# A change to a kernel

A Trainium2 kernel in raw Bass. Each change is traced through the code before it is run; then its result is given, and at the end why.

## The inputs

From the reference program:

~~~python
kernel_name = 'mk_xattn_ffn_d1_seqx_r4_0ca18f'
~~~

The reference program's inputs, by name, type and shape:

~~~text
x: float32 [16, 128, 1024]
ctx_4096: float32 [16, 128, 1024]
L0_xattn_Wq: float32 [512, 128]
L0_xattn_Wk: float32 [512, 128]
L0_xattn_Wv: float32 [512, 128]
L0_xattn_Wo: float32 [128, 512]
L0_xattn_bo: float32 [128]
L0_xattn_g: float32 [1, 128, 1]
L0_ffn_Wq: float32 [64, 1024]
L0_ffn_Wr: float32 [48, 64]
L0_ffn_aux_keys: float32 [256, 64]
L0_ffn_aux_values: float32 [256, 1024]
L0_ffn_Wvd: float32 [64, 1024]
L0_ffn_Wvu: float32 [1024, 64]
L0_ffn_Wu1: float32 [256, 1024]
L0_ffn_bu1: float32 [256]
L0_ffn_Wu2: float32 [1, 256]
L0_ffn_bu2: float32 [1]
L0_ffn_gate_w1: float32 []
L0_ffn_gate_bias: float32 []
L0_ffn_log_rel: float32 [256]
~~~

## The kernel

This version passes the check below. Parts that the changes do not touch are left out, as marked.

~~~python
import concourse.bass as bass
from concourse import mybir
from contextlib import ExitStack
F32 = mybir.dt.float32
F32R = mybir.dt.float32r
ALU = mybir.AluOpType
ACT = mybir.ActivationFunctionType
AX = mybir.AxisListType.X
P = 128
B = 16
C = 128
N = 1024
H, DH = 8, 64
HD = H * DH
T = HD // P
J = N // P
HALF = N // 2
PAIR = 2 * H
EARLY = 8
YB = 4
HX = 3
BY_VECTOR = 4
BLK = 32
QUAD = P // BLK
MOVED = 16 * QUAD * QUAD
BY_BLOCKS = (0, 1)
BY_PE = tuple(i for i in range(4) if i not in BY_BLOCKS)
OUT_ORDER = BY_PE + BY_BLOCKS
RESIDUAL_BY_VECTOR = B - 3
LN_EPS = 1e-5
NORM_FLOOR = 1e-24
BOT, RDIM, NSLOT, TOPK, VB = 64, 48, 256, 8, 64
UH = N // 4
UQ = UH + BOT
NEG = -3.0e38
TAU_LOW, TAU_HIGH, EARLY_EXIT = 0.5, 2.0, 0.05
def wait(engine, sem, value):
    if value > 0:
        engine.wait_ge(sem, value)
def place(h):
    return (h % 2) * (H // 2) + h // 2
def turned_by_pe(b, i):
    return len(BY_PE) * b + sum(t <= i for t in BY_PE)
def attention_ffn_kernel(nc, x, x_cols, ctx_rows, ctx_cols, WqT_raw, WkT_raw, Wv_rows, WoT_rows, bo_row, g_row, Wuq_cols,
# ... lines 45 to 47 left out
    with ctx:
        def sb(name, shape, dt=F32, scope=ctx):
            return scope.enter_context(nc.sbuf_tensor(name, shape, dt))
        def sem(name):
            return ctx.enter_context(nc.semaphore(name))
        X = sb("x_all", [P, B, N])
# ... lines 54 to 60 left out
        VV = sb("VV", [P, NSLOT // P, P])
# ... lines 62 to 105 left out
        U = sb("U", [P, H, C], scope=att)
        att.close()
        q_turned = nc.dram_tensor("q_turned", (2, P, QUAD, T * P), F32, kind="Internal").ap()
        o_turned = nc.dram_tensor("o_turned", (B, P, N), F32, kind="Internal").ap()
# ... lines 110 to 121 left out
        Wuq_in = sb("Wuq_in", [P, J, UQ], scope=ffn)
# ... lines 123 to 160 left out
        def ps(name, shape):
            return ctx.enter_context(nc.psum_tensor(name, shape, F32))
# ... lines 163 to 168 left out
        def k_psum(b, i):
            return q_slot if b == 0 and i % 2 else k_slot
        def unit_psum(b):
            return k_slot[:, b % 2 * HALF:(b % 2 + 1) * HALF]
        def early_step(b, i):
            return 4 * (b - B - 1) + i
# ... lines 175 to 177 left out
        def score_psum(b):
            return turn[:, b * HALF:(b + 1) * HALF] if b < 2 else small[b % 2]
        def query_psum(b):
            return q_slot[:, b % 2 * HALF:b % 2 * HALF + P]
        def last_parts(b):
            return [slice(0, HALF), slice(HALF, N)] if b == B - 1 else [slice(0, N)]
        logtotal_psum = gm[:, HALF - 1:HALF]
        colsum_psum = k_slot[:, HALF:HALF + UQ]
# ... lines 186 to 229 left out
        k_moved = [sem(f"k_moved{k}") for k in range(2)]
# ... lines 231 to 237 left out
        q_prod = sem("q_prod")
# ... lines 239 to 283 left out
        colsum_prod = sem("colsum_prod")
        wuq_centred = sem("wuq_centred")
# ... lines 286 to 320 left out
        PERIODS = B + 3
        TABLES, FFN_DMAS = 3, 4
        def has(b):
            return 0 <= b < B
        def moved(b):
            return MOVED * b - MOVED // 2 if b else 0
        @block.sync
        def _(sp):
            def load_ctx(b):
                wait(sp, ctx_hi_done, b)
                wait(sp, ctx_lo_done, b)
                sp.dma_start(ctx_in[:, :], ctx_rows[b]).then_inc(ctx_loaded, 16)
            def load_ctxT(b):
                wait(sp, g_prod, 2 * (b - 1))
                sp.dma_start(ctxT[:, b % 2, :, :], ctx_cols[b]).then_inc(ctxT_in[b % 2], 16)
            def load_x(b):
                sp.dma_start(X[:, b, :], x[b]).then_inc(x_in[b % 2], 16)
            def move_k(b, half):
                sp.wait_ge(k_T, 4 * b + 2 * half + 2)
                wait(sp, g_prod, 2 * (b - 1) + half + 1)
                for q in range(QUAD):
                    for a in range(QUAD // 2 if b == 0 or (b, half) == (B - 1, 1) else QUAD):
                        sp.dma_start(ekT[q * BLK:(q + 1) * BLK, 2 * half:2 * half + 2, a, :],
                                     kt[a * BLK:(a + 1) * BLK, 2 * half:2 * half + 2,
                                        q * J * BLK:(q + 1) * J * BLK]).then_inc(k_moved[half], 16)
            def q_out(b):
                sp.wait_ge(q_blocks, 2 * b + 2)
                wait(sp, q_back, 16 * QUAD * (b - 1))
                sp.dma_start(q_turned[b % 2].rearrange("p q x -> p (q x)"),
                             qt[:, :, :].rearrange("p i x -> p (i x)")).then_inc(q_written, 16)
            def load_hx(n):
                wait(sp, hT_lo_done, n - HX + 1)
                sp.dma_start(hx[:, n % HX, :], x_cols[n]).then_inc(hx_in[n % HX], 16)
            def load_ho(n):
                wait(sp, h_added, n - 1)
                sp.wait_ge(o_stored[n % 2], 16 * (n // 2 + 1))
                sp.dma_start(ho[:, n % 2, :], o_turned[n]).then_inc(ho_in[n % 2], 16)
            def ffn_tables():
                sp.wait_ge(wuq_lo, 1)
                sp.dma_start(bu1[:, :], bu1_row.broadcast_to([P, UH])).then_inc(bu1_in, 16)
                sp.wait_ge(q_prod, 4 * B)
                load_ho(1)
                load_hx(2)
                sp.wait_ge(q_prod, 4 * B)
                sp.wait_ge(g_prod, 2 * B)
                sp.wait_ge(m_prod, B)
                for src, dst in ((Wu2_row.broadcast_to([P, UH]), Wu2[:, :]),
                                 (bu2_row.broadcast_to([P, 1]), bu2[:, :]),
                                 (gate_w_row.broadcast_to([P, 1]), gate_w[:, :]),
                                 (gate_b_row.broadcast_to([P, 1]), gate_b[:, :])):
                    sp.dma_start(dst, src).then_inc(ffn_in, 16)
                sp.dma_start(WvuT_in[:, :], WvuT_raw).then_inc(wvu_in, 16)
            sp.dma_start(WkT_in, WkT_raw).then_inc(k_weights_in, 16)
            load_ctx(0)
            load_x(0)
            sp.dma_start(WqT_in, WqT_raw).then_inc(q_weights_in, 16)
            sp.dma_start(Wv_in, Wv_rows).then_inc(head_weights_in, 16)
            sp.dma_start(WoT_in, WoT_rows).then_inc(head_weights_in, 16)
            load_ctxT(0)
            load_ctx(1)
            load_x(1)
            sp.dma_start(ident[:, :], identity).then_inc(ident_in, 16)
            sp.dma_start(bo_bc[:, :], bo_row.broadcast_to([P, C])).then_inc(side_in, 16)
            sp.dma_start(g_bc[:, :], g_row.broadcast_to([P, C])).then_inc(side_in, 16)
            load_ctxT(1)
            for b in range(B + 1):
                if 2 <= b + 1 < B:
                    load_x(b + 1)
                if 2 <= b < B:
                    load_ctxT(b)
                if has(b):
                    move_k(b, 0)
                if b == B:
                    for half in range(2):
                        sp.wait_ge(k_moved[half], moved(B))
                    load_hx(0)
                    load_ho(0)
                    load_hx(1)
                if has(b - 1):
                    q_out(b - 1)
                if 2 <= b + 2 < B:
                    load_ctx(b + 2)
                if has(b):
                    move_k(b, 1)
                if b == B:
                    ffn_tables()
            for n in range(2, B):
                if n > 2:
                    load_hx(n)
                load_ho(n)
            for b in range(B - BY_VECTOR):
                sp.wait_ge(y_ready, b + 1)
                sp.dma_start(out[b], y_out[:, b % YB, :]).then_inc(out_stored[b % YB], 16)
            parts = 0
# ... lines 415 to 422 left out
        def _(pe):
            def product(dst, lhs, rhs):
                nc.tensor.matmul(dst, lhs[0], rhs[0], start=True, stop=False)
                nc.tensor.matmul(dst, lhs[1], rhs[0], start=False, stop=False)
                return nc.tensor.matmul(dst, lhs[0], rhs[1], start=False, stop=True)
            def k_tile(b, i):
                pe.wait_ge(ctx_lo_done, b + 1)
                wait(pe, k_exp, 4 * b + i - (4 * b + i <= 4))
                for n in range(2):
                    cols = slice(n * HALF, (n + 1) * HALF)
                    last = product(k_psum(b, i)[:, cols], [w[:, i * P:(i + 1) * P] for w in WkT],
                                   [ctx_hi[:, b % 2, cols], ctx_lo[:, b % 2, cols]])
                last.then_inc(k_prod, 1)
            def q_pair(b, i):
                pe.wait_ge(x_split, b + 1)
                wait(pe, q_sub, 4 * b + i)
                for n in range(2):
                    rows = slice((2 * i + n) * P, (2 * i + n + 1) * P)
                    last = product(q_slot[:, n * HALF:(n + 1) * HALF],
                                   [xn_hi[:, b % 2, rows], xn_lo[:, b % 2, rows]], [w[:, :] for w in WqT])
                last.then_inc(q_prod, 1)
            def q_turn(b, i):
                pe.wait_ge(q_mul, 4 * b + i + 1)
                for t in range(T):
                    for n in range(2):
                        last = nc.tensor.transpose(turn[:, (2 * t + n) * P:(2 * t + n + 1) * P],
                                                   qs_sb[:, i % 2, n * HALF + t * P:n * HALF + (t + 1) * P],
                                                   ident[:, :])
                last.then_inc(q_T, 1)
            def g_part(b, half, js):
                if js[0] == 0:
                    pe.wait_ge(k_moved[half], moved(b + 1))
                    if b == 0:
                        pe.wait_ge(k_moved_first[half], MOVED // 2)
# ... lines 457 to 465 left out
            def m_product(b):
                pe.wait_ge(g_copied, b + 1)
                for h in range(H):
                    r = DH * (h % 2)
                    last = nc.tensor.matmul(gm[r:r + DH, (h // 2) * C:(h // 2 + 1) * C],
                                            g_sb[:, h * DH:(h + 1) * DH], U[:, place(h), :], start=True, stop=True)
                last.then_inc(m_prod, 1)
# ... lines 473 to 493 left out
            def o_turn(b):
                pe.wait_ge(o_final, b + 1)
                for j in range(J):
                    if j // 2 in BY_BLOCKS:
                        cols = turn[:, 0:QUAD * P].rearrange("p (m a x) -> p a m x", m=QUAD, a=QUAD)[:, j, :, :]
                    else:
                        cols = turn[:, j * P:(j + 1) * P]
                    last = nc.tensor.transpose(cols, o_sb[:, b % 2, j, :], ident[:, :])
                last.then_inc(o_T, 1)
            def head_products():
                pe.wait_ge(head_weights_in, 16 * 2)
                for h in range(H):
                    r = DH * (h % 2)
                    last = nc.tensor.matmul(turn[:, place(h) * C:(place(h) + 1) * C], Wv_in[r:r + DH, h // 2, :],
                                            WoT_in[r:r + DH, h // 2, :], start=True, stop=True)
                last.then_inc(u_prod, 1)
            def value_products(s):
                pe.wait_ge(values_in, 16 * 2)
                for j in range(J):
                    last = nc.tensor.matmul(ob[:, s * VB:(s + 1) * VB], valuesT[:, j, s * P:(s + 1) * P],
                                            WvdT[:, j, :], start=(j == 0), stop=(j == J - 1))
                last.then_inc(vv_prod, 1)
            def router_product():
                pe.wait_ge(table_in, 16 * TABLES)
                nc.tensor.matmul(ob[0:RDIM, NSLOT:2 * NSLOT], WrT, keysT, start=True, stop=True).then_inc(rk_prod, 1)
            def score_product():
                pe.wait_ge(vv_copied, 1)
                pe.wait_ge(rk_copied, 1)
                nc.tensor.matmul(ob[0:BOT, 0:NSLOT], Wr_in, rkT, start=True, stop=True).then_inc(b1_prod, 1)
            def column_sums():
                pe.wait_ge(k_exp, 4 * B)
                pe.wait_ge(wuq_in, 16)
                for j in range(J):
                    last = nc.tensor.matmul(colsum_psum, ones[:, :], Wuq_in[:, j, :], start=(j == 0), stop=(j == J - 1))
                last.then_inc(colsum_prod, 1)
            def hidden_products(b, k):
                pe.wait_ge(hT_hi_done, b + 1)
# ... lines 531 to 539 left out
            def query_transpose(b, k):
                if b == 0:
                    pe.wait_ge(q_sub, 4 * B)
                    pe.wait_ge(query_ones, 1)
                pe.wait_ge(rows_copied, b + 1)
                wait(pe, query_done, b - 1)
                nc.tensor.transpose(query_psum(b), q_rows[:, k, :], ident[:, :]).then_inc(rows_T, 1)
            def score(b):
                pe.wait_ge(query_done, b + 1)
                if b >= 4:
                    pe.wait_ge(masked, b - 1)
                nc.tensor.matmul(score_psum(b), query[:, b, :], scoreB[:, :], start=True, stop=True).then_inc(scores, 1)
            def hidden_step(b):
                if b == 0:
                    pe.wait_ge(wuq_hi, 1)
                    pe.wait_ge(wuq_lo, 1)
                if b == EARLY + 5:
                    pe.wait_ge(logsum_done, 1)
                    pe.wait_ge(mt_copied, B)
                    nc.tensor.matmul(logtotal_psum, ones[:, :], logsum[:, :], start=True, stop=True).then_inc(logtotal, 1)
                if b < B:
                    hidden_products(b, b % 2)
                if b > 0:
                    query_transpose(b - 1, (b - 1) % 2)
                if b == B - 2:
                    pe.wait_ge(log_rel_in, 16 * 2)
                    pe.wait_ge(x1_done, B)
                    for n in range(2):
                        score(n)
                if b == B - 1:
                    pe.wait_ge(normv_step, 1)
                    pe.wait_ge(o_copied, 2 * B)
                    for n in range(2, 4):
                        score(n)
            used = []
            def take_turn(user, b, i=0):
                if used:
                    copied, n = used.pop()
                    pe.wait_ge(copied, n)
                if user is q_turn:
                    used.append((q_copied, turned_by_pe(b, i)))
                elif b < RESIDUAL_BY_VECTOR:
                    used.append((o_back, b + 1))
                else:
                    used.append((x1_done, b + 1))
            pe.wait_ge(k_weights, 2)
            for b in range(PERIODS):
                p, o, e = b - 1, b - 2, b - 3
                for i in range(4):
                    if has(b):
                        k_tile(b, i)
                    if b == 1 and i == 0:
                        value_products(0)
                    if b == 1 and i == 1:
                        value_products(1)
                        router_product()
                    qb, qi = (p, i - 2) if i >= 2 else (o, i + 2)
                    if has(qb) and qi in BY_PE:
                        if qb == 0 and qi == BY_PE[0]:
                            pe.wait_ge(u_done, 1)
                            pe.wait_ge(ident_in, 16)
                        take_turn(q_turn, qb, qi)
                        q_turn(qb, qi)
                    if has(p):
                        if p == 0 and i == 0:
                            pe.wait_ge(q_weights, 2)
                            pe.wait_ge(k_exp, 4)
# ... lines 607 to 611 left out
                        if i == 3:
                            m_product(p)
                    if b == B + 1 and i > 0:
                        hidden_step(early_step(b, i))
                    if has(o):
                        o_pair(o, i)
                    if has(p) and i == 2:
                        g_part(p, 1, range(0, 8))
                    if has(e) and i == 2:
                        take_turn(o_turn, e)
                        o_turn(e)
                    if b == 0 and i == 3:
                        head_products()
                    if b == 1 and i == 2:
                        score_product()
                    if b == B and i == 1:
                        column_sums()
                    if early_step(b, i) >= 0 and (b > B + 1 or i == 0):
                        hidden_step(early_step(b, i))
            for b in range(EARLY, B + 1):
                hidden_step(b)
            def w_transpose(b, k):
                pe.wait_ge(w_done, b + 1)
                wait(pe, wT_copied, b)
                for s in range(NSLOT // P):
                    last = nc.tensor.transpose(w_psum[:, s * C:(s + 1) * C], w_sb[:, k, s * P:(s + 1) * P],
                                               ident[:, :])
                last.then_inc(w_T, 1)
            def z_product(b, k):
                pe.wait_ge(wT_copied, b + 1)
                if b == 0:
                    pe.wait_ge(masked, 2)
                wait(pe, z_split, b)
                for s in range(NSLOT // P):
                    last = nc.tensor.matmul(z_psum, VV[:, s, :], wT[:, k, s, :], start=(s == 0),
                                            stop=(s == NSLOT // P - 1))
                last.then_inc(z_prod, 1)
# ... lines 649 to 674 left out
        def _(act):
            def ctx_high(b):
                act.wait_ge(ctx_loaded, 16 * (b + 1))
                wait(act, k_prod, 4 * (b - 1))
                nc.scalar.copy(ctx_hi[:, b % 2, :], ctx_in[:, :]).then_inc(ctx_hi_done, 1)
            def x_layernorm(b):
                act.wait_ge(x_rstd, b + 1)
                act.wait_ge(x_nb, b + 1)
                wait(act, x_split, b)
                nc.scalar.activation(xn[:, :], X[:, b, :], ACT.Identity, bias=nb[:, :],
                                     scale=rstd[:, :]).then_inc(x_norm, 1)
            def x_high(b):
                act.wait_ge(x_norm, b + 1)
                wait(act, q_prod, 4 * (b - 1))
                nc.scalar.copy(xn_hi[:, b % 2, :], xn[:, :]).then_inc(x_hi, 1)
            def k_exponential(b, i):
                act.wait_ge(k_max, 4 * b + i + 1)
                wait(act, k_T, 4 * b + i - 1)
                wait(act, krec_done, b - 1)
                nc.scalar.activation(ek[:, i % 2, :], k_psum(b, i)[:, :], ACT.Exp, bias=nkm[:, i:i + 1],
                                     accum_out=ksum[:, b % 2, i:i + 1]).then_inc(k_exp, 1)
            def g_copy(b):
                act.wait_ge(g_prod, 2 * (b + 1))
                wait(act, m_prod, b)
                nc.scalar.copy(g_sb[:, :], gm[:, :]).then_inc(g_copied, 1)
            def q_exponential(b, i):
                act.wait_ge(q_sub, 4 * b + i + 1)
                nc.scalar.activation(qs_sb[:, i % 2, :], qs_sb[:, i % 2, :], ACT.Exp).then_inc(q_exp, 1)
            def q_copy(b, i):
                act.wait_ge(q_T, turned_by_pe(b, i))
                wait(act, o_prod, 4 * (b - 1) + OUT_ORDER.index(i) + 1)
                nc.scalar.copy(q_hd[:, i, :], turn[:, :]).then_inc(q_copied, 1)
            def q_in(b):
# ... lines 708 to 713 left out
                for q in range(QUAD):
                    nc.scalar.dma_start(q_hd[q * BLK:(q + 1) * BLK, 0:2, :].rearrange("r i (a x) -> r (i a) x", a=2),
                                 q_turned[b % 2, :, q, :].rearrange("(a r) x -> r a x", a=QUAD)).then_inc(q_back, 16)
            def move_last():
                act.wait_ge(k_T, 4 * B)
                act.wait_ge(g_prod, 2 * (B - 1))
                for q in range(QUAD):
                    for a in range(QUAD // 2, QUAD):
                        nc.scalar.dma_start(ekT[q * BLK:(q + 1) * BLK, 2:4, a, :],
                                            kt[a * BLK:(a + 1) * BLK, 2:4, q * J * BLK:(q + 1) * J * BLK]).then_inc(k_moved[1], 16)
            def o_copy(b, half):
                act.wait_ge(o_prod, 4 * b + 2 * (half + 1))
# ... lines 726 to 733 left out
            def o_square(b, half):
                act.wait_ge(o_copied, 2 * b + half + 1)
                wait(act, rn_pow, b)
                wait(act, l2_sum, 2 * b + half)
                first = 2 * OUT_ORDER[2 * half]
                for j in range(first, first + 4):
                    last = nc.scalar.activation(junk[:, j % 4, :], o_sb[:, b % 2, j, :], ACT.Square,
                                                accum_out=l2[:, j:j + 1])
                last.then_inc(l2_sum, 1)
            def o_scale(b):
                act.wait_ge(o_T, b + 1)
                act.wait_ge(o_stored[b % 2], 16 * (b // 2 + 1))
                wait(act, nm2_done, b - 1)
                nc.scalar.activation(o_sb[:, b % 2, :, :].rearrange("p j c -> p (j c)"), turn[:, :], ACT.Copy,
                                     accum_out=osum[:, b % 2:b % 2 + 1]).then_inc(o_back, 1)
            def o_store(b):
                act.wait_ge(o_final, b + 1)
                nc.scalar.dma_start(o_turned[b], o_sb[:, b % 2, :, :].rearrange("p j c -> p (j c)")).then_inc(
                    o_stored[b % 2], 16)
            def square_sum(b):
                act.wait_ge(x1_done, b + 1)
                act.wait_ge(nm2_done, b + 1)
                wait(act, ve2_done, b)
                nc.scalar.activation(o_sb[:, b % 2, :, :].rearrange("p j c -> p (j c)"), X[:, b, :], ACT.Square,
                                     bias=nm2[:, b % 2:b % 2 + 1], accum_out=ssq[:, :]).then_inc(ssq_done, 1)
            def mt_scale(b):
                act.wait_ge(m_prod, b + 1)
                act.wait_ge(krec_done, b + 1)
                wait(act, o_prod, 4 * (b - 1))
                for t in range(T):
                    last = nc.scalar.mul(mt_sb[:, b % 2, t, :], gm[:, t * C:(t + 1) * C], krec[:, t:t + 1])
                last.then_inc(mt_copied, 1)
            def hidden_sum(b):
                act.wait_ge(nb2_done, b + 1)
                act.wait_ge(one_rstd2_done, b + 1)
                nc.scalar.activation(X[:, b, :], X[:, b, :], ACT.Identity, bias=nb2[:, b, :],
                                     scale=one_rstd2[:, b, :]).then_inc(y_done, 1)
            def hT_high(b, k):
                act.wait_ge(h_added, b + 1)
                wait(act, units_prod, b - 1)
                nc.scalar.copy(hT[0][:, k, :, :], hx[:, b % HX, :].rearrange("p (j c) -> p j c", j=J)).then_inc(hT_hi_done, 1)
            def unit_gelu(b, k):
                act.wait_ge(units_biased, b + 1)
                nc.scalar.activation(units[:, k, :], units[:, k, :], ACT.Gelu_apprx_tanh).then_inc(gelu_done, 1)
            def unit_sum(b, k):
                act.wait_ge(gelu_weighted, b + 1)
                nc.scalar.activation(units[:, k, :], units[:, k, :], ACT.Identity,
                                     accum_out=learned[:, b, :]).then_inc(learned_done, 1)
            def hidden_step(b):
                if b + 1 < B:
                    hT_high(b + 1, (b + 1) % 2)
                if has(b - 1):
                    unit_gelu(b - 1, (b - 1) % 2)
                if has(b):
                    hidden_sum(b)
                if b == EARLY + 3:
                    act.wait_ge(varh_step, 2)
                    nc.scalar.activation(logv[:, :], varh[:, :], ACT.Ln, bias=ones[:, 0:1]).then_inc(logv_done, 1)
                if 0 < b < B:
                    unit_sum(b - 1, (b - 1) % 2)
# ... lines 794 to 806 left out
            for b in range(PERIODS):
                p, o, e = b - 1, b - 2, b - 3
                for i in range(4):
                    if i == 0 and has(o):
                        mt_scale(o)
                    if b == B + 1 and i == 0:
                        act.wait_ge(q_prod, 4 * B)
                        hT_high(0, 0)
                    if i == 0 and has(e):
                        o_copy(e, 1)
                    if i == 2 and has(o):
                        o_copy(o, 0)
                    if i == 1 and has(o):
                        q_in(o)
                    qb, qi = (p, i - 1) if i else (o, 3)
                    if has(qb):
                        q_exponential(qb, qi)
                    qb, qi = (p, i - 2) if i >= 2 else (o, i + 2)
                    if has(qb) and qi in BY_PE:
                        q_copy(qb, qi)
                    if b == B and i == 0:
                        act.wait_ge(k_prod, 4 * B)
                        act.wait_ge(ctx_lo_done, B)
                        nc.scalar.dma_start(Wuq_in[:, :, :], Wuq_cols).then_inc(wuq_in, 16)
                    if b == B and i == 0:
                        move_last()
                    if 0 < b < B:
                        k_exponential(b, i)
                    if i == 1 and 0 < b and has(b + 1):
                        ctx_high(b + 1)
                    if i == 0 and has(e):
                        o_square(e, 1)
                    if i == 3 and has(o):
                        o_square(o, 0)
                    if i == 3 and 0 <= e < RESIDUAL_BY_VECTOR:
                        o_scale(e)
                    if i == 1 and 0 < b < B:
                        x_layernorm(b)
                    if i == 1 and 0 <= e - 1 < RESIDUAL_BY_VECTOR:
                        square_sum(e - 1)
                    if b == B and i == 3:
                        act.wait_ge(wuq_centred, 1)
                        nc.scalar.copy(WuqT[0][:, :, :], Wuq_in[:, :, :]).then_inc(wuq_hi, 1)
                    if i == 2:
                        if has(e):
                            o_store(e)
                        if has(p):
                            g_copy(p)
                        if 0 < b < B:
                            x_high(b)
                    if b == 1 and i == 0:
                        act.wait_ge(u_prod, 1)
                        nc.scalar.mul(U[:, :, :].rearrange("p h c -> p (h c)"), turn[:, :],
                                      float(DH) ** -0.5).then_inc(u_done, 1)
                    if b == 1 and i == 1:
                        act.wait_ge(vv_prod, NSLOT // P)
# ... lines 863 to 878 left out
            def softmax_exp(b, k):
                act.wait_ge(logits_ready, b + 1)
                wait(act, w_T, b - 1)
                nc.scalar.activation(w_sb[:, k, :], logits[:, k, :], ACT.Exp, bias=nlmax[:, k:k + 1],
                                     accum_out=wsum[:, b, :]).then_inc(w_done, 1)
            def wT_copy(b, k):
                act.wait_ge(w_T, b + 1)
                wait(act, z_prod, b - 1)
                nc.scalar.copy(wT[:, k, :, :].rearrange("p s c -> p (s c)"), w_psum).then_inc(wT_copied, 1)
            def zT_copy(b, k):
                act.wait_ge(z_prod, b + 1)
                wait(act, f_prod, b - 1)
                nc.scalar.copy(zT[:, k, :], z_psum).then_inc(z_copied, 1)
            def f_scale(b, k):
                act.wait_ge(oscale_done, b // 2 + 1)
                act.wait_ge(f_prod, b + 1)
                wait(act, out_stored[b % YB], 16 * (b // YB))
                nc.scalar.mul(y_out[:, b % YB, :], slot[k][:, :], oscale[:, b, :]).then_inc(f_scaled, 1)
# ... lines 897 to 916 left out
        def _(pool):
            def ctx_low(b):
                pool.wait_ge(ctx_hi_done, b + 1)
                nc.gpsimd.tensor_tensor(ctx_lo[:, b % 2, :], ctx_in[:, :], ctx_hi[:, b % 2, :].bitcast(F32),
                                        ALU.subtract).then_inc(ctx_lo_done, 1)
            def rstd_pow(b):
                pool.wait_ge(x_mv, b + 1)
                wait(pool, x_norm, b)
                nc.gpsimd.tensor_scalar(ve[:, :], mv1[:, b, 1:2], LN_EPS, None, ALU.add).then_inc(x_ve, 1)
                pool.wait_ge(x_ve, b + 1)
                nc.gpsimd.tensor_tensor(rstd[:, :], ve[:, :], half_neg[:, 0:1], ALU.pow).then_inc(x_rstd, 1)
                if b > 0:
                    pool.wait_ge(x_rstd, b + 1)
                    nc.gpsimd.tensor_tensor(mr[:, :], mv1[:, b, 0:1], rstd[:, :], ALU.mult).then_inc(x_mr, 1)
                    pool.wait_ge(x_mr, b)
                    nc.gpsimd.tensor_scalar(nb[:, :], mr[:, :], -1.0, None, ALU.mult).then_inc(x_nb, 1)
            def x_low(b):
                pool.wait_ge(x_hi, b + 1)
                nc.gpsimd.tensor_tensor(xn_lo[:, b % 2, :], xn[:, :], xn_hi[:, b % 2, :].bitcast(F32),
                                        ALU.subtract).then_inc(x_split, 1)
            def q_scale(b, i):
                pool.wait_ge(q_rec, 4 * b + i + 1)
                e = qs_sb[:, i % 2, :].rearrange("p (m d) -> p m d", d=DH)
                nc.gpsimd.tensor_tensor(e, e, qrec[:, i % 2, :].unsqueeze(2).broadcast_to([P, PAIR, DH]),
                                        ALU.mult).then_inc(q_mul, 1)
            def mt_bias(b):
                pool.wait_ge(mt_copied, b + 1)
                pool.wait_ge(bo_halved, 1)
                nc.gpsimd.tensor_tensor(mt_sb[:, b % 2, 0, :], mt_sb[:, b % 2, 0, :], bo_bc[:, :],
                                        ALU.add).then_inc(mt_biased, 1)
            def norm_scale(b):
                pool.wait_ge(l2_sum, 2 * (b + 1))
                nc.gpsimd.tensor_scalar(l2c[:, :], l2[:, :], NORM_FLOOR, None, ALU.max).then_inc(l2_clamped, 1)
                pool.wait_ge(l2_clamped, b + 1)
                nc.gpsimd.tensor_tensor(rn[:, :], l2c[:, :], half_neg[:, 0:J], ALU.pow).then_inc(rn_pow, 1)
                pool.wait_ge(rn_pow, b + 1)
                nc.gpsimd.tensor_tensor(o_sb[:, b % 2, :, :], o_sb[:, b % 2, :, :],
                                        rn[:, :].unsqueeze(2).broadcast_to([P, J, C]), ALU.mult).then_inc(o_scaled, 1)
                pool.wait_ge(o_scaled, b + 1)
                pool.wait_ge(g_scaled, 1)
                nc.gpsimd.tensor_tensor(o_sb[:, b % 2, :, :], o_sb[:, b % 2, :, :],
                                        g_bc[:, :].unsqueeze(1).broadcast_to([P, J, C]), ALU.mult).then_inc(o_final, 1)
            def residual(b):
                pool.wait_ge(o_back, b + 1)
                nc.gpsimd.tensor_tensor(X[:, b, :], X[:, b, :], o_sb[:, b % 2, :, :].rearrange("p j c -> p (j c)"),
                                        ALU.add).then_inc(x1_done, 1)
                nc.gpsimd.tensor_scalar(mv2[:, b, 0:1], osum[:, b % 2:b % 2 + 1], 1.0 / N, mv1[:, b, 0:1], ALU.mult,
                                        ALU.add).then_inc(mean2_done, 1)
                pool.wait_ge(mean2_done, b + 1)
                wait(pool, ssq_done, b - 1)
                nc.gpsimd.tensor_scalar(nm2[:, b % 2:b % 2 + 1], mv2[:, b, 0:1], -1.0, None,
                                        ALU.mult).then_inc(nm2_done, 1)
            def rstd2_pow(b):
                if b < RESIDUAL_BY_VECTOR:
                    pool.wait_ge(ssq_done, b + 1)
                    nc.gpsimd.tensor_scalar(mv2[:, b, 1:2], ssq[:, :], 1.0 / N, None, ALU.mult).then_inc(mv2_done, 1)
                pool.wait_ge(mv2_done, b + 1)
                nc.gpsimd.tensor_scalar(ve2[:, :], mv2[:, b, 1:2], LN_EPS, None, ALU.add).then_inc(ve2_done, 1)
                pool.wait_ge(ve2_done, b + 1)
                nc.gpsimd.tensor_tensor(rstd2[:, b, :], ve2[:, :], half_neg[:, 0:1], ALU.pow).then_inc(rstd2_done, 1)
                pool.wait_ge(rstd2_done, b + 1)
                nc.gpsimd.tensor_tensor(mr2[:, :], mv2[:, b, 0:1], rstd2[:, b, :], ALU.mult).then_inc(mr2_done, 1)
                pool.wait_ge(mr2_done, b + 1)
                nc.gpsimd.tensor_scalar(nb2[:, b, :], mr2[:, :], -1.0, None, ALU.mult).then_inc(nb2_done, 1)
                nc.gpsimd.tensor_scalar(one_rstd2[:, b, :], rstd2[:, b, :], 1.0, None, ALU.add).then_inc(one_rstd2_done, 1)
            def h_add(b):
                pool.wait_ge(hx_in[b % HX], 16 * (b // HX + 1))
                pool.wait_ge(ho_in[b % 2], 16 * (b // 2 + 1))
                nc.gpsimd.tensor_tensor(hx[:, b % HX, :], hx[:, b % HX, :], ho[:, b % 2, :], ALU.add).then_inc(h_added, 1)
            nc.gpsimd.memset(half_neg[:, :], -0.5).then_inc(consts, 1)
            nc.gpsimd.memset(ones[:, :], 1.0).then_inc(consts, 1)
# ... lines 988 to 990 left out
            def move_k(half):
                pool.wait_ge(k_T, 2 * half + 2)
                for q in range(QUAD):
                    for a in range(QUAD // 2, QUAD):
                        nc.gpsimd.dma_start(ekT[q * BLK:(q + 1) * BLK, 2 * half:2 * half + 2, a, :],
                                            kt[a * BLK:(a + 1) * BLK, 2 * half:2 * half + 2,
                                               q * J * BLK:(q + 1) * J * BLK]).then_inc(k_moved_first[half], 16)
# ... lines 998 to 1009 left out
            for b in range(PERIODS):
                p, o, e = b - 1, b - 2, b - 3
                for i in range(4):
# ... lines 1013 to 1016 left out
                    if i == 3 and 0 < b < B:
                        x_low(b)
                    qb, qi = (p, i - 1) if i else (o, 3)
                    if has(qb):
                        q_scale(qb, qi)
                    if i == 2 and b > 0 and has(b + 1):
                        ctx_low(b + 1)
                    if i == 0 and 0 < b < B:
                        rstd_pow(b)
                    if i == 2 and has(e - 1) and e - 1 >= RESIDUAL_BY_VECTOR:
                        rstd2_pow(e - 1)
                    if i == 3 and 0 <= e - 1 < RESIDUAL_BY_VECTOR:
                        rstd2_pow(e - 1)
                    if i == 1 and has(e):
                        norm_scale(e)
                    if b == B and i == 3:
                        for half in range(2):
                            pool.wait_ge(k_moved[half], moved(B))
                        h_add(0)
                    if b == B + 1 and i == 0:
                        h_add(1)
                    if early_step(b, i) == 0:
                        pool.wait_ge(q_prod, 4 * B)
                        nc.gpsimd.memset(q_rows[:, :, BOT:P], 1.0).then_inc(query_ones, 1)
                    if early_step(b, i) >= 0:
                        h_add(early_step(b, i) + 2)
            rstd2_pow(B - 1)
            def output_scale(b):
                pool.wait_ge(wrec_done, b // 2 + 1)
                pool.wait_ge(gate_done, 1)
                nc.gpsimd.tensor_tensor(oscale[:, b:b + 2, :], wrec[:, b:b + 2, :], gate[:, b:b + 2, :],
                                        ALU.mult).then_inc(oscale_done, 1)
            for b in range(EARLY, B):
                if b + 2 < B:
# ... lines 1051 to 1056 left out
            for b in range(B - BY_VECTOR):
# ... lines 1058 to 1061 left out
                nc.gpsimd.tensor_tensor(y_out[:, b % YB, :], y_out[:, b % YB, :], X[:, b, :],
                                        ALU.add).then_inc(y_ready, 1)
            output_scale(B - 2)
        @block.vector
        def _(dve):
            V = nc.vector
            def x_statistics(b):
                dve.wait_ge(x_in[b % 2], 16 * (b // 2 + 1))
                for s in range(2):
                    V.bn_stats(st1[:, 6 * s:6 * s + 6], X[:, b, s * HALF:(s + 1) * HALF]).then_inc(x_stats, 1)
                dve.wait_ge(x_stats, 2 * (b + 1))
                wait(dve, x_nb, b)
                wait(dve, x_rstd, b)
                V.bn_aggr(mv1[:, b, :], st1[:, :]).then_inc(x_mv, 1)
            def x_bias():
                dve.wait_ge(x_rstd, 1)
                V.scalar_tensor_tensor(nb[:, :], mv1[:, 0, 0:1], -1.0, rstd[:, :], ALU.mult,
                                       ALU.mult).then_inc(x_nb, 1)
            def k_maximum(b, i):
                dve.wait_ge(k_prod, 4 * b + i + 1)
                V.tensor_reduce(nkm[:, i:i + 1], k_psum(b, i)[:, :], AX, ALU.max, negate=True).then_inc(k_max, 1)
            def k_turn(b, i):
                dve.wait_ge(k_exp, 4 * b + i + 1)
                wait(dve, k_moved[i // 2], moved(b))
                if b == 1:
                    dve.wait_ge(k_moved_first[i // 2], MOVED // 2)
                V.transpose(kt[:, i, :], ek[:, i % 2, :]).then_inc(k_T, 1)
            def k_scale(b):
                dve.wait_ge(k_exp, 4 * (b + 1))
                wait(dve, mt_copied, b)
                V.reciprocal(krec[:, :], ksum[:, b % 2, :]).then_inc(krec_done, 1)
            def q_shift(b, i):
                n = 4 * b + i
                q = q_slot[:, :].rearrange("p (m d) -> p m d", d=DH)
                dve.wait_ge(q_prod, n + 1)
                wait(dve, q_sub, n)
                V.tensor_reduce(qm[:, :], q, AX, ALU.max).then_inc(q_max, 1)
# ... lines 1099 to 1103 left out
                V.tensor_tensor(qs_sb[:, i % 2, :].rearrange("p (m d) -> p m d", d=DH), q,
                                qm[:, :].unsqueeze(2).broadcast_to([P, PAIR, DH]), ALU.subtract).then_inc(q_sub, 1)
            def q_reciprocal(b, i):
                n = 4 * b + i
                dve.wait_ge(q_exp, n + 1)
                wait(dve, q_rec, n)
                V.tensor_reduce(qsum[:, :], qs_sb[:, i % 2, :].rearrange("p (m d) -> p m d", d=DH), AX,
                                ALU.add).then_inc(q_sum, 1)
                dve.wait_ge(q_sum, n + 1)
                wait(dve, q_mul, n - 1)
                V.reciprocal(qrec[:, i % 2, :], qsum[:, :]).then_inc(q_rec, 1)
# ... lines 1115 to 1123 left out
            def residual(b):
                dve.wait_ge(o_T, b + 1)
                dve.wait_ge(x1_done, b)
                V.tensor_tensor(X[:, b, :], turn[:, :], X[:, b, :], ALU.add).then_inc(x1_done, 1)
            def statistics(b):
                dve.wait_ge(x1_done, b + 1)
                wait(dve, mv2_done, b)
                for s in range(2):
                    V.bn_stats(st2[:, 6 * s:6 * s + 6], X[:, b, s * HALF:(s + 1) * HALF]).then_inc(stats2, 1)
                dve.wait_ge(stats2, 2 * (b - RESIDUAL_BY_VECTOR + 1))
                V.bn_aggr(mv2[:, b, :], st2[:, :]).then_inc(mv2_done, 1)
            def hT_low(b, k):
                dve.wait_ge(hT_hi_done, b + 1)
                wait(dve, units_prod, b - 1)
                V.tensor_tensor(hT[1][:, k, :, :], hx[:, b % HX, :].rearrange("p (j c) -> p j c", j=J),
                                hT[0][:, k, :, :].bitcast(F32), ALU.subtract).then_inc(hT_lo_done, 1)
            def unit_bias(b, k):
                dve.wait_ge(units_prod, b + 1)
                if b == 0:
                    dve.wait_ge(bu1_in, 16)
                dve.wait_ge(rstd2_done, b + 1)
                wait(dve, learned_done, b - 1)
                V.scalar_tensor_tensor(units[:, k, :], unit_psum(b)[:, 0:UH], rstd2[:, b, :], bu1[:, :],
                                       ALU.mult, ALU.add).then_inc(units_biased, 1)
            def query_rows(b, k):
                wait(dve, rows_T, b - 1)
                V.tensor_scalar_mul(q_rows[:, k, 0:BOT], unit_psum(b)[:, UH:UQ], rstd2[:, b, :]).then_inc(rows_copied, 1)
            def query_copy(b, k):
                dve.wait_ge(rows_T, b + 1)
                V.tensor_copy(query[:, b, :], query_psum(b)).then_inc(query_done, 1)
            def unit_weights(b, k):
                dve.wait_ge(gelu_done, b + 1)
                V.tensor_tensor(units[:, k, :], units[:, k, :], Wu2[:, :], ALU.mult).then_inc(gelu_weighted, 1)
# ... lines 1157 to 1165 left out
            def gate_argument():
                dve.wait_ge(normv_step, 4)
                dve.wait_ge(gate_tanh, 1)
                V.scalar_tensor_tensor(gb[:, :], ga[:, :], 1.25, normv[:, :], ALU.mult, ALU.add).then_inc(gate_step, 1)
                dve.wait_ge(gate_step, 1)
                V.tensor_scalar(ga[:, :], gb[:, :], 0.0, 5.0, ALU.max, ALU.min).then_inc(gate_step, 1)
                dve.wait_ge(gate_step, 2)
                V.tensor_scalar(gb[:, :], ga[:, :], -TAU_LOW, 1.0 / (TAU_HIGH - TAU_LOW), ALU.add,
                                ALU.mult).then_inc(gate_step, 1)
                dve.wait_ge(gate_step, 3)
                V.tensor_scalar(ga[:, :], gb[:, :], 0.0, 1.0, ALU.max, ALU.min).then_inc(gate_arg, 1)
            def gate_value():
                dve.wait_ge(gate_tanh, 2)
                V.tensor_scalar(ga[:, :], gb[:, :], 0.5, 0.5, ALU.mult, ALU.add).then_inc(gate_step, 1)
                dve.wait_ge(gate_step, 4)
                V.scalar_tensor_tensor(gate[:, :, 0], ga[:, :], EARLY_EXIT, ga[:, :], ALU.is_ge,
                                       ALU.mult).then_inc(gate_done, 1)
            def top_max(b):
                dve.wait_ge(scores, b + 1)
                V.max(top8[:, b % 2, :], score_psum(b)[:, 0:NSLOT]).then_inc(top_step, 1)
            def top_replace(b):
                dve.wait_ge(top_step, 2 * b + 1)
                wait(dve, outside_done, b)
                V.match_replace(replaced[:, :], top8[:, b % 2, :], score_psum(b)[:, 0:NSLOT], NEG).then_inc(top_step, 1)
            def top_mask(b):
                dve.wait_ge(top_step, 2 * b + 2)
                wait(dve, masked, b)
                V.tensor_tensor(outside[:, :], replaced[:, :], score_psum(b)[:, 0:NSLOT],
                                ALU.is_equal).then_inc(outside_done, 1)
            def top_logits(b):
                dve.wait_ge(outside_done, b + 1)
                wait(dve, w_done, b - 1)
                V.scalar_tensor_tensor(logits[:, b % 2, :], outside[:, :], NEG, score_psum(b)[:, NSLOT:2 * NSLOT],
                                       ALU.mult, ALU.add).then_inc(masked, 1)
            def logit_max(b):
                dve.wait_ge(masked, b + 1)
                V.tensor_reduce(nlmax[:, b % 2:b % 2 + 1], logits[:, b % 2, :], AX, ALU.max,
                                negate=True).then_inc(logits_ready, 1)
            def weight_reciprocal(b):
                dve.wait_ge(w_done, b + 2)
                V.reciprocal(wrec[:, b:b + 2, :], wsum[:, b:b + 2, :]).then_inc(wrec_done, 1)
            def z_low(b, k):
                dve.wait_ge(z_copied, b + 1)
                V.tensor_tensor(zT[VB:P, k, :], z_psum[VB:P, :], zT[VB:P, k, :].bitcast(F32),
                                ALU.subtract).then_inc(z_split, 1)
            def finish(b, k):
                dve.wait_ge(oscale_done, b // 2 + 1)
                dve.wait_ge(f_prod, b + 1)
                dve.wait_ge(y_done, b + 1)
                wait(dve, out_stored[b % YB], 16 * (b // YB))
                for cols in last_parts(b):
                    V.scalar_tensor_tensor(y_out[:, b % YB, cols], slot[k][:, cols], oscale[:, b, :], X[:, b, cols],
                                           ALU.mult, ALU.add).then_inc(y_last, 1)
            def hidden_step(b):
                if b == 1:
                    dve.wait_ge(ffn_in, 16 * FFN_DMAS)
                if b == 0:
                    for half in range(2):
                        dve.wait_ge(k_moved[half], moved(B))
                if b + 1 < B:
                    hT_low(b + 1, (b + 1) % 2)
                if b == B - 1:
                    top_max(0)
                    top_replace(0)
                    top_mask(0)
                    top_max(1)
                    top_logits(0)
                if b == B:
                    top_replace(1)
                    top_mask(1)
                    top_logits(1)
                if has(b - 1):
                    unit_weights(b - 1, (b - 1) % 2)
                if b == B - 1:
                    logit_max(0)
                if b == B:
                    logit_max(1)
                    top_max(2)
                if b < B:
                    unit_bias(b, b % 2)
                    query_rows(b, b % 2)
                if has(b - 1):
                    query_copy(b - 1, (b - 1) % 2)
            def weights_low(weights, raw, done):
                dve.wait_ge(done, 1)
                V.tensor_tensor(weights[1][:, :], raw, weights[0][:, :].bitcast(F32), ALU.subtract).then_inc(done, 1)
            weights_low(WkT, WkT_in, k_weights)
            dve.wait_ge(ctx_hi_done, 1)
            V.tensor_tensor(ctx_lo[:, 0, :], ctx_in[:, :], ctx_hi[:, 0, :].bitcast(F32),
                            ALU.subtract).then_inc(ctx_lo_done, 1)
            x_statistics(0)
            weights_low(WqT, WqT_in, q_weights)
            x_bias()
            k_maximum(0, 0)
            for i in range(1, 4):
                k_maximum(0, i)
                k_turn(0, i - 1)
            for b in range(PERIODS):
                p, o, e = b - 1, b - 2, b - 3
                for i in range(4):
                    kb, ki = (b, i - 1) if i else (p, 3)
                    if has(kb) and b > 0:
                        k_turn(kb, ki)
                    if b == B + 1 and i == 0:
                        hT_low(0, 0)
                    if 0 < b < B:
                        k_maximum(b, i)
                    qb, qi = (p, i - 1) if i else (o, 3)
                    if has(qb):
                        q_reciprocal(qb, qi)
                    if i == 0 and 0 < b < B:
                        x_statistics(b)
                    if i == 1:
                        if has(p):
                            k_scale(p)
                    qb, qi = (p, i - 2) if i >= 2 else (o, i + 2)
                    if has(qb) and qi in BY_BLOCKS:
                        q_block_turn(qb, qi)
                    if has(p):
                        q_shift(p, i)
                    if i == 3 and has(e) and e >= RESIDUAL_BY_VECTOR:
                        residual(e)
                    if i == 1 and has(e - 1) and e - 1 >= RESIDUAL_BY_VECTOR:
                        statistics(e - 1)
                    if b == 0 and i == 3:
                        dve.wait_ge(side_in, 16 * 2)
                        V.tensor_scalar_mul(bo_bc[:, :], bo_bc[:, :], 0.5).then_inc(bo_halved, 1)
                        V.tensor_scalar_mul(g_bc[:, :], g_bc[:, :], float(C) ** 0.5).then_inc(g_scaled, 1)
                    if b == B and i == 2:
                        dve.wait_ge(colsum_prod, 1)
                        V.scalar_tensor_tensor(Wuq_in[:, :, :], colsum_psum.unsqueeze(1).broadcast_to([P, J, UQ]), -1.0 / N,
                                               Wuq_in[:, :, :], ALU.mult, ALU.add).then_inc(wuq_centred, 1)
                    if b == B and i == 3:
                        dve.wait_ge(k_T, 4 * B)
                        dve.wait_ge(wuq_hi, 1)
                        V.tensor_tensor(WuqT[1][:, :, :], Wuq_in[:, :, :], WuqT[0][:, :, :].bitcast(F32),
                                        ALU.subtract).then_inc(wuq_lo, 1)
                    if early_step(b, i) >= 0:
                        hidden_step(early_step(b, i))
            statistics(B - 1)
            for n, src in enumerate((bu2, gate_w, gate_b)):
                last = V.tensor_scalar_mul(half3[:, n:n + 1], src[:, :], 0.5)
            last.then_inc(half3_done, 1)
            dve.wait_ge(rstd2_done, B)
            V.tensor_tensor(varh[:, :], mv2[:, :, 1], rstd2[:, :, 0], ALU.mult).then_inc(varh_step, 1)
            dve.wait_ge(varh_step, 1)
            V.tensor_tensor(varh[:, :], varh[:, :], rstd2[:, :, 0], ALU.mult).then_inc(varh_step, 1)
            for b in range(EARLY, B + 1):
                if b == EARLY + 1:
# ... lines 1315 to 1344 left out
INPUTS = ["x", "ctx_4096", "L0_xattn_Wq", "L0_xattn_Wk", "L0_xattn_Wv", "L0_xattn_Wo", "L0_xattn_bo", "L0_xattn_g",
# ... lines 1346 to 1350 left out
    def tiles(m):
        return m.reshape(-1, P, m.shape[1]).transpose(1, 0, 2)
    def row(name):
        return a[name].reshape(1, -1)
# ... lines 1355 to 1384 left out
def kernel(**inputs):
# ... lines 1386 to 1390 left out
    aps = {n: nc.dram_tensor(n, a.shape, mybir.dt.from_np(a.dtype), kind="ExternalInput").ap()
           for n, a in arrays.items()}
    out = nc.dram_tensor("out", (B, C, N), F32, kind="ExternalOutput").ap()
# ... lines 1394 to 1397 left out
~~~

## The check

Each version is built for the chip and then run in the instruction-level simulator with its race detector on. The run must end, and the outputs must be finite and agree with the reference within bounds. A version can fail by a data race, a semaphore race, a deadlock, NaN or inf, wrong values, a read of memory that it has not written, or a refusal by the build. The simulator fills memory that was never written with NaN and refuses most reads of bytes that still belong to an earlier tile.

## Change 1, to the kernel above

~~~diff
--- before.py
+++ after.py
@@ -359,9 +359,6 @@
                 sp.wait_ge(wuq_lo, 1)
                 sp.dma_start(bu1[:, :], bu1_row.broadcast_to([P, UH])).then_inc(bu1_in, 16)
                 sp.wait_ge(q_prod, 4 * B)
-                load_ho(1)
-                load_hx(2)
-                sp.wait_ge(q_prod, 4 * B)
                 sp.wait_ge(g_prod, 2 * B)
                 sp.wait_ge(m_prod, B)
                 for src, dst in ((Wu2_row.broadcast_to([P, UH]), Wu2[:, :]),
@@ -396,6 +393,9 @@
                     load_hx(0)
                     load_ho(0)
                     load_hx(1)
+                    sp.wait_ge(q_prod, 4 * B)
+                    load_ho(1)
+                    load_hx(2)
                 if has(b - 1):
                     q_out(b - 1)
                 if 2 <= b + 2 < B:
@@ -588,6 +588,8 @@
                 for i in range(4):
                     if has(b):
                         k_tile(b, i)
+                    if b == B and i == 1:
+                        column_sums()
                     if b == 1 and i == 0:
                         value_products(0)
                     if b == 1 and i == 1:
@@ -624,8 +626,6 @@
                         head_products()
                     if b == 1 and i == 2:
                         score_product()
-                    if b == B and i == 1:
-                        column_sums()
                     if early_step(b, i) >= 0 and (b > B + 1 or i == 0):
                         hidden_step(early_step(b, i))
             for b in range(EARLY, B + 1):
@@ -825,13 +825,13 @@
                     if has(qb) and qi in BY_PE:
                         q_copy(qb, qi)
                     if b == B and i == 0:
+                        move_last()
+                    if 0 < b < B:
+                        k_exponential(b, i)
+                    if b == B - 1 and i == 3:
                         act.wait_ge(k_prod, 4 * B)
                         act.wait_ge(ctx_lo_done, B)
                         nc.scalar.dma_start(Wuq_in[:, :, :], Wuq_cols).then_inc(wuq_in, 16)
-                    if b == B and i == 0:
-                        move_last()
-                    if 0 < b < B:
-                        k_exponential(b, i)
                     if i == 1 and 0 < b and has(b + 1):
                         ctx_high(b + 1)
                     if i == 0 and has(e):
@@ -844,7 +844,7 @@
                         x_layernorm(b)
                     if i == 1 and 0 <= e - 1 < RESIDUAL_BY_VECTOR:
                         square_sum(e - 1)
-                    if b == B and i == 3:
+                    if b == B and i == 1:
                         act.wait_ge(wuq_centred, 1)
                         nc.scalar.copy(WuqT[0][:, :, :], Wuq_in[:, :, :]).then_inc(wuq_hi, 1)
                     if i == 2:
@@ -1029,9 +1029,7 @@
                         rstd2_pow(e - 1)
                     if i == 1 and has(e):
                         norm_scale(e)
-                    if b == B and i == 3:
-                        for half in range(2):
-                            pool.wait_ge(k_moved[half], moved(B))
+                    if b == B and i == 2:
                         h_add(0)
                     if b == B + 1 and i == 0:
                         h_add(1)
@@ -1266,6 +1264,10 @@
                     kb, ki = (b, i - 1) if i else (p, 3)
                     if has(kb) and b > 0:
                         k_turn(kb, ki)
+                    if b == B and i == 1:
+                        dve.wait_ge(colsum_prod, 1)
+                        V.scalar_tensor_tensor(Wuq_in[:, :, :], colsum_psum.unsqueeze(1).broadcast_to([P, J, UQ]), -1.0 / N,
+                                               Wuq_in[:, :, :], ALU.mult, ALU.add).then_inc(wuq_centred, 1)
                     if b == B + 1 and i == 0:
                         hT_low(0, 0)
                     if 0 < b < B:
@@ -1291,11 +1293,7 @@
                         dve.wait_ge(side_in, 16 * 2)
                         V.tensor_scalar_mul(bo_bc[:, :], bo_bc[:, :], 0.5).then_inc(bo_halved, 1)
                         V.tensor_scalar_mul(g_bc[:, :], g_bc[:, :], float(C) ** 0.5).then_inc(g_scaled, 1)
-                    if b == B and i == 2:
-                        dve.wait_ge(colsum_prod, 1)
-                        V.scalar_tensor_tensor(Wuq_in[:, :, :], colsum_psum.unsqueeze(1).broadcast_to([P, J, UQ]), -1.0 / N,
-                                               Wuq_in[:, :, :], ALU.mult, ALU.add).then_inc(wuq_centred, 1)
-                    if b == B and i == 3:
+                    if b == B and i == 1:
                         dve.wait_ge(k_T, 4 * B)
                         dve.wait_ge(wuq_hi, 1)
                         V.tensor_tensor(WuqT[1][:, :, :], Wuq_in[:, :, :], WuqT[0][:, :, :].bitcast(F32),
~~~

### Trace

1. The hunks, in order.
- `ffn_tables`: drops `load_ho(1)`, `load_hx(2)` and one of two `sp.wait_ge(q_prod, 4 * B)`.
- SP at `b == B`: adds the `q_prod` wait and those two loads after `load_hx(1)`, before `q_out(B - 1)`. Touches `ho[1]`, `hx[2]`, `ho_in[1]`, `hx_in[2]`.
- PE: `column_sums()` moves from the end to the start of trip b=16, i=1. Touches `k_slot` columns 512:640 and `colsum_prod`.
- ACT: the `Wuq_in` load moves from (16,0) to (15,3), after `k_exponential`. Its waits travel with it.
- ACT: the `WuqT[0]` copy moves from (16,3) to (16,1).
- Pool: `h_add(0)` moves from (16,3) to (16,2); two `k_moved` waits are removed.
- DVE: the centring of `Wuq_in` moves from (16,2) to the start of (16,1).
- DVE: `WuqT[1]` moves from (16,3) to the end of (16,1), with its waits.

2. SP loads: are the counts right? `load_ho(1)` has `wait(sp, h_added, 0)`, which emits nothing, and `o_stored[1] >= 16`, met by `o_store(1)` on ACT at b=4. `load_hx(2)` has `wait(sp, hT_lo_done, 0)`, also nothing. Later, the loop starts with `load_ho(2)` and skips `load_hx(2)` because of `if n > 2`. Each load is issued once, and `hx_in[2]` reaches 16 as `h_add(2)` expects.

3. Can SP now hang, since `q_out(15)` is behind `q_prod >= 64`? The 64th increment comes from `q_pair(15, 3)` on PE at (16,3), waiting on `q_sub >= 63`. Before it PE runs `o_pair(14, i)`, `q_turn(14, 2)`, `q_turn(14, 3)`, both `g_part(15, ...)` and `o_turn(13)`. The transposed queries of batch 14 come through `q_out(14)`, which SP issued at b=15. `g_part(15)` needs `k_moved[half] >= moved(16) = 3968`: SP issues 128 + 15·256 for half 0; for half 1 it issues 128 + 14·256 + 128 and `move_last` adds 128. Both total 3968. SP has issued its part before b=16. `q_in(15)` is the user of `q_out(15)`, on ACT at (17,1). The bodies of `o_pair`, `g_part`, `q_in` and `q_block_turn` are left out in part; the printed lines show no loop back to `q_out(15)`.

4. Do the moved loads overwrite live bytes? The overlay addresses are left out. Formerly they followed `wuq_lo`, `q_blocks` 32 (through `q_out(15)`) and `q_prod` 64. Now they follow `k_moved` 3968 on both halves and `q_prod` 64. PE issue and completion order for matmuls is program order, as the Trainium skill's tensor engine page states, so `q_prod` 64 also covers `k_tile` reads and all reads of the split x. `k_moved` covers `k_T` 64. In the old order completion of `q_out(15)` was not waited on before these loads. The `q_prod` wait is the explicit guard, and it is retained directly before the loads.

5. The `Wuq_in` load at ACT (15,3): can it hang? `k_exponential(15, 3)`, just ahead, already waits `k_max >= 64`, hence `k_prod` 64. `ctx_lo_done >= 16` comes from Pool `ctx_low(15)` at (14,2). Neither depends on ACT beyond (15,3). The explicit guards `k_prod` 64 and `ctx_lo_done` 16 are the same, naming the context buffers as the old owners. The load is an ACT-queue DMA with a 16 increment, as before.

6. `column_sums` at the start of (16,1): is `k_slot` free? `pe.wait_ge(k_exp, 4 * B)` means ACT has read the last tile, and `k_exponential(15, 3)` followed `k_maximum`. The bank of columns 512:640 is then idle until `unit_psum`, whose PE user waits for `wuq_hi` and `wuq_lo`. `wuq_in` was issued at (15,3). PE waits only for work of ACT b=15, so the bank and the wait both close.

7. DVE centring at the top of (16,1). It needs `colsum_prod`; PE reaches it after (16,0): `q_turn(14, 2)`, `q_pair(15, 0)`, the first part of `g_part(15, 0, ...)`, `o_pair(14, 0)`. These need `q_mul` from Pool at (15,3), `q_sub` 60 from DVE at (15,3), `k_moved[0]` 3968 from SP at b=15, and ACT work of (16,0) such as `mt_scale(14)` with `krec_done` 15 from DVE (15,1). ACT (16,0) also runs `q_exponential(14, 3)`, after `q_shift(14, 3)` at (15,3). `move_last` needs `k_T` 64 from the DVE turn at (16,0). Nothing asks for DVE (16,1).

8. ACT copy at (16,1) against DVE's tail: is there a cycle? ACT before it: `q_in(14)`, `q_exponential(15, 0)` needing `q_sub` 61 from DVE (16,0), `q_copy(14, 3)` needing PE (16,1), and `square_sum(12)` needing Pool `residual(12)`. That residual depends on `o_scale(12)` at ACT (15,3); its Pool call site is left out. Pool's `q_scale(15, 0)` needs `q_rec` 61, which DVE produces before its `wuq_hi` wait. DVE between the two moved pieces also runs `k_scale(15)`, needing `mt_copied` 15 from ACT (16,0), and `q_shift(15, 1)`, needing `q_prod` 62 from PE (16,1). PE needs `q_sub` 61 for that. The final `wuq_hi` wait then needs only the ACT copy, whose `wuq_centred` was raised earlier. No cycle appears.

9. Does `WuqT[0]` lose an implied order? At (16,3) ACT had passed `g_copy(15)`, so `g_prod` 32, and `q_exponential(15, 2)`, so `q_sub` 63. At (16,1) it has not. Were the tile laid over `ekT` or the context columns read by `g_part(15)`, a race would follow. The addresses are left out. The explicit waits in the code point elsewhere: buffers that reuse matmul operands of that stage state `sp.wait_ge(g_prod, 2 * B)`, while `WuqT[1]` states `k_T` and `WuqT[0]` only `wuq_centred`. That chain, with `move_last` on ACT, gives `k_T` 64, `k_exp` 64, `k_prod` 64. This cannot be fully closed on the printed lines and remains the main risk.

10. Pool without its `k_moved` waits. `h_add(0)` waits `hx_in[0] >= 16` and `ho_in[0] >= 16`; SP issued those DMAs after `sp.wait_ge(k_moved[half], moved(B))`, so the order is carried through the loads. The later `memset` of `q_rows` follows `h_add(0)` on Pool and has its own `q_prod` wait, so it inherits the same ordering. At (16,2) Pool may stall for the loads, but SP has no Pool (16,2) dependency ahead of them.

11. Tail of `ffn_tables`: it still waits `wuq_lo`, `q_prod`, `g_prod` 32 and `m_prod` 16. `wuq_lo` now comes earlier. Its other loads keep their guards.

12. Weighing. No cycle and no miscount was found, and arithmetic is unchanged. The riskiest new access is the ACT write of `WuqT[0]` at (16,1), ordered by `act.wait_ge(wuq_centred, 1)` and the earlier `k_T` wait; a hidden overlay over operands of `g_part(15)` would make it a data race. The stated waits suggest none, so a pass is the likelier forecast.

Verdict before the run: it passes the check (chance of passing: 70 in 100).

### Result

The version passed the check. It also gave the right result on a Trainium2 chip.

## Why change 1 passed

A near version deadlocked:

~~~text
DeadlockException: Deadlock detected!
simulate(): machine quiescent with 6 timeline(s) still parked — deadlock:
  Core 0: PL waits for SP, SP waits for DVE, DVE waits for PL.
  Core 0: PL is stuck at I-6152 (EventSemaphore, just before kernel.py:985): hx_in0 (Sem203) is 0 and must be >= 16. SP I-746 (DMACopy, kernel.py:353) would add 16, but comes 489 instructions after I-196, where SP is stuck; 5 more instructions would add to it.
[cut]
~~~

From that version to this one:

~~~diff
--- before.py
+++ after.py
@@ -1030,5 +1030,4 @@
                     if i == 1 and has(e):
                         norm_scale(e)
-                        h_add(0)
                     if b == B and i == 2:
                         h_add(0)
~~~

The riskiest placement is `h_add(0)` on Pool. It waits `hx_in[b % HX]` and `ho_in[b % 2]` for 16, and SP issues those loads only in its `b == B` block, after `sp.wait_ge(k_moved[half], moved(B))`. The guard `if b == B and i == 2:` keeps the call there, once. By then SP needs nothing from Pool at (16,2) or later: `k_T` 64 comes from DVE at (16,0), the last 128 of `k_moved[1]` from `move_last` at ACT (16,0), and `o_stored[0]` 16 from an earlier store. The loads, issued after the `k_moved` waits, also carry the order that Pool's two removed waits gave.

The near version had one more `h_add(0)` under `if i == 1 and has(e):`, which is first true at b = 3. There Pool meets the wait 13 trips before SP's `load_hx(0)`. The message shows this: PL at I-6152 needs `hx_in0` at 16 while it is 0; the DMA that would add it, SP I-746, comes 489 instructions after I-196, where SP is stuck; SP waits for DVE and DVE for PL. The cut message does not name DVE's wait; the printed code points to `q_mul`. Pool stops at (3,1) with `q_mul` at 9, and DVE's `q_reciprocal(2, 3)` at (4,0) needs 10, if the left-out body of `q_block_turn` does not stop DVE sooner. The deciding rule, from code and message, is that each engine's stream blocks at an unmet wait, so a later load in a dependent stream never issues.

The trace in hindsight. Step 10 decided it: `h_add(0)` at (16,2) waits for loads that SP issues without needing Pool at that point. Steps 1 and 6 are false in one number: "columns 512:640". `UQ = UH + BOT` is 256 + 64 = 320, so `colsum_psum` spans 512:832, still inside the half 512:1024, and step 6's conclusion stands. The other counts hold on recount: 3968, 128 + 15·256, `k_max` 64, `q_sub` 60, 61 and 63, `q_rec` 61.

Step 9's overlay doubt and step 4's overlay argument rested on left-out addresses; the simulator's race check settles them for the simulator, and the separate chip run gave a right result. Steps 3 and 8 also leaned on left-out bodies or call sites. No second fault was claimed.

To carry over. When a call that waits for a DMA moves to an earlier trip of an engine's stream, find the trip in which the issuing engine starts that DMA, check that nothing before it needs the stalled engine's later work, and check this for every trip in which the call's guard is true.
